# A change to a kernel

A Trainium2 kernel in Tile for eight cores. Each change is traced through the code before it is run; then its result is given, and at the end why.

## The inputs

From the reference program:

~~~python
kernel_name = 'mk_conv_seq_d1_conv_nchw512_372756'
_drawn_inputs = setup_float32
def setup_float32(seed: int = 0):
    np.random.seed(seed)
    _w = jnp.asarray
    def _rec_inputs():
        import jax
        import jax.numpy as jnp
        _gk = jax.random.key(0)
        x = 7.22e-05 + 1 * jax.random.normal(jax.random.fold_in(_gk, 1), (16, 512, 32, 32), jnp.float32)
        return x
    x = _rec_inputs()
    def _L0_conv_setup():
        import jax, jax.numpy as jnp
        import numpy as np
        NUM_GROUPS = 32
        EPS = 1e-06
        NUM_HEADS = 8
        def group_norm32(x, gamma, beta):
            b, c, h, w = x.shape
            xf = x.astype(jnp.float32).reshape(b, NUM_GROUPS, -1)
            mean = xf.mean(axis=-1, keepdims=True)
            var = xf.var(axis=-1, keepdims=True)
            xn = ((xf - mean) * jax.lax.rsqrt(var + EPS)).reshape(b, c, h, w)
            xn = xn * gamma[None, :, None, None] + beta[None, :, None, None]
            return xn.astype(x.dtype)
        key = jax.random.key(0)
        ks = jax.random.split(key, 4)
        b, c, h, w = (16, 512, 32, 32)
        x = jax.random.normal(ks[0], (b, c, h, w), dtype=jnp.float32)
        w_qkv = jax.random.normal(ks[1], (3 * c, c), dtype=jnp.float32) * (1.0 / np.sqrt(c))
        b_qkv = jnp.zeros((3 * c,), dtype=jnp.float32)
        w_proj = jax.random.normal(ks[2], (c, c), dtype=jnp.float32) * (1.0 / np.sqrt(c))
        b_proj = jnp.zeros((c,), dtype=jnp.float32)
        gamma = jnp.ones((c,), dtype=jnp.float32)
        beta = jnp.zeros((c,), dtype=jnp.float32)
        return {'x': x, 'w_qkv': w_qkv, 'b_qkv': b_qkv, 'w_proj': w_proj, 'b_proj': b_proj, 'gamma': gamma, 'beta': beta}
    _L0_conv_all = _L0_conv_setup()
    _L0_conv_in = {k: v for k, v in _L0_conv_all.items() if k in ('w_qkv', 'b_qkv', 'w_proj', 'b_proj', 'gamma', 'beta', )}
    del _L0_conv_all
    return {
        "x": x,
        "L0_conv_w_qkv": _L0_conv_in["w_qkv"],
        "L0_conv_b_qkv": _L0_conv_in["b_qkv"],
        "L0_conv_w_proj": _L0_conv_in["w_proj"],
        "L0_conv_b_proj": _L0_conv_in["b_proj"],
        "L0_conv_gamma": _L0_conv_in["gamma"],
        "L0_conv_beta": _L0_conv_in["beta"],
    }
def setup_float32(seed=0):
    import zlib
    import numpy as np
    out = dict(_drawn_inputs(seed))
    spreads = {'L0_conv_b_qkv': (0.0, 0.1),
     'L0_conv_b_proj': (0.0, 0.1),
     'L0_conv_gamma': (1.0, 0.2),
     'L0_conv_beta': (0.0, 0.1)}
    factors = {}
    for name, (base, spread) in spreads.items():
        noise = np.random.default_rng([zlib.crc32(name.encode()), seed]).standard_normal(out[name].shape)
        drawn = base * np.exp(spread * noise) if base else spread * noise
        out[name] = jnp.asarray(drawn.astype(out[name].dtype))
    for name, factor in factors.items():
        out[name] = (out[name] * factor).astype(out[name].dtype)
    return out
def setup_inputs():
    return {k: jnp.asarray(v).astype(jnp.bfloat16) for k, v in setup_float32(0).items()}
~~~

## The kernel

This version passes the check below.

~~~python
import concourse.bass as bass
import concourse.tile as tile
from concourse import mybir
from concourse.masks import make_identity
from concourse.libnrt import PhysicalAddress
from concourse.kernels.custom_comms.operand import get_peer_info
BF = mybir.dt.bfloat16
F32 = mybir.dt.float32
ACT = mybir.ActivationFunctionType
OP = mybir.AluOpType
ET = mybir.EngineType
L2P = {PhysicalAddress.from_phys(p).to_logical(): PhysicalAddress.from_phys(p) for p in range(128)}
NB = 2
NT = 4
HW = 1024
SCALE = 0.125
EPS = 1e-6
SLICES = {0: [(0, 512), (512, 512)], 1: [(0, 512), (512, 256), (768, 256)]}
def input_shard_spec():
    return {"x": (("core_a", "core_b", "hbm"), None, None, None)}
class Step:
    __slots__ = ("b", "si", "n0", "ns", "pair", "ms", "unit")
class Unit:
    __slots__ = ("b", "si", "n0", "ns", "pair", "steps", "idx", "ptiles")
def build_units():
    units = []
    for b in range(NB):
        combos = []
        if b == 0:
            for pair in range(4):
                for si, (n0, ns) in enumerate(SLICES[b]):
                    combos.append((si, n0, ns, pair))
        else:
            for si, (n0, ns) in enumerate(SLICES[b]):
                for pair in range(4):
                    combos.append((si, n0, ns, pair))
        for si, n0, ns, pair in combos:
            u = Unit()
            u.b, u.si, u.n0, u.ns, u.pair, u.idx = b, si, n0, ns, pair, len(units)
            u.steps = []
            u.ptiles = {}
            units.append(u)
    steps = []
    for u in units:
        per = 512 // u.ns
        for m0 in range(0, 8, per):
            s = Step()
            s.b, s.si, s.n0, s.ns, s.pair, s.unit = u.b, u.si, u.n0, u.ns, u.pair, u
            s.ms = list(range(m0, m0 + per))
            u.steps.append(len(steps))
            steps.append(s)
    return units, steps
def kernel(tc, ins, outs):
    nc = tc.nc
    out = outs[0]
    x, wqkv, bqkv = ins["x"], ins["L0_conv_w_qkv"], ins["L0_conv_b_qkv"]
    wproj, bproj = ins["L0_conv_w_proj"], ins["L0_conv_b_proj"]
    gamma, beta = ins["L0_conv_gamma"], ins["L0_conv_beta"]
    units, steps = build_units()
    pieces = [(b, si, n0, ns) for b in range(NB) for si, (n0, ns) in enumerate(SLICES[b])]
    land = {}
    for b, si, n0, ns in pieces:
        land[b, si] = nc.dram_tensor(f"land_{b}_{si}", [8, 128, NT * ns], BF)
    from contextlib import ExitStack
    with ExitStack() as st:
        def pool(name, bufs=1, **kw):
            return st.enter_context(tc.tile_pool(name=name, bufs=bufs, **kw))
        const = pool("const")
        psS = pool("psS", 2, space=bass.MemoryType.PSUM)
        psA = pool("psA", 2, space=bass.MemoryType.PSUM)
        psM = pool("psM", 2, space=bass.MemoryType.PSUM)
        ppool = pool("ppool", 20)
        work = pool("work", 2)
        opool = pool("opool", 3)
        xs = [const.tile([128, NT, HW], BF, name=f"x{b}") for b in range(NB)]
        xn = [const.tile([128, NT, HW], BF, name=f"xn{b}") for b in range(NB)]
        wT = const.tile([128, NT, 1536], BF, name="wT")
        wpT = const.tile([128, NT, 512], BF, name="wpT")
        qk = [[const.tile([128, 2, HW], BF, name=f"qk{b}_{p}") for p in range(4)] for b in range(NB)]
        vv = [[const.tile([128, 8, 65], BF, name=f"v{b}_{m}") for m in range(8)] for b in range(NB)]
        ident = const.tile([128, 128], BF, name="ident")
        gmat = const.tile([128, 128], F32, name="gmat")
        par = const.tile([24, 128], BF, name="par")
        parT = const.tile([128, 24], F32, name="parT")
        bvb = const.tile([128, 512], BF, name="bvb")
        rzall = const.tile([128, 128], F32, name="rzall")
        def xsrc(b, t):
            return x[b, t * 128:(t + 1) * 128].rearrange("p h w -> p (h w)")
        for t in range(NT):
            eng = nc.sync if t % 2 == 0 else nc.scalar
            eng.dma_start(out=xs[0][:, t], in_=xsrc(0, t))
        nc.scalar.dma_start(out=par[0:4], in_=gamma.rearrange("(t p) -> t p", p=128))
        nc.scalar.dma_start(out=par[4:8], in_=beta.rearrange("(t p) -> t p", p=128))
        nc.scalar.dma_start(out=par[8:12], in_=bproj.rearrange("(t p) -> t p", p=128))
        nc.scalar.dma_start(out=par[12:24], in_=bqkv.rearrange("(t p) -> t p", p=128))
        for k in range(NT):
            for o0, on in ((0, 512), (512, 512)):
                nc.sync.dma_start(out=wT[:, k, o0:o0 + on], in_=wqkv[o0:o0 + on, k * 128:(k + 1) * 128], transpose=True)
        for k in range(NT):
            nc.sync.dma_start(out=wT[:, k, 1024:1536], in_=wqkv[1024:1536, k * 128:(k + 1) * 128], transpose=True)
        for k in range(NT):
            nc.sync.dma_start(out=wpT[:, k, :], in_=wproj[:, k * 128:(k + 1) * 128], transpose=True)
        nc.scalar.dma_start(out=bvb[:], in_=bqkv[1024:1536].rearrange("(a n) -> a n", a=1).to_broadcast([128, 512]))
        for t in range(NT):
            nc.scalar.dma_start(out=xs[1][:, t], in_=xsrc(1, t))
        make_identity(nc, ident[:])
        nc.gpsimd.memset(gmat[:], 1.0 / 16)
        nc.gpsimd.affine_select(out=gmat[:].rearrange("p (g j) -> p g j", j=16), in_=gmat[:].rearrange("p (g j) -> p g j", j=16),
                                pattern=[[-16, 8], [0, 16]], compare_op=OP.is_ge, fill=0.0, base=0, channel_multiplier=1)
        nc.gpsimd.affine_select(out=gmat[:].rearrange("p (g j) -> p g j", j=16), in_=gmat[:].rearrange("p (g j) -> p g j", j=16),
                                pattern=[[16, 8], [0, 16]], compare_op=OP.is_ge, fill=0.0, base=15, channel_multiplier=-1)
        for b in range(NB):
            for m in range(8):
                nc.gpsimd.memset(vv[b][m][:, :, 64:65], 1.0)
        def mm_tile(shape, dtype, name):
            return psM.tile(shape, dtype, name=name, tag="mm")
        ptp = mm_tile([128, 24], BF, "ptp")
        nc.tensor.transpose(ptp[:], par[:], ident[0:24, 0:24])
        nc.vector.tensor_copy(parT[:], ptp[:])
        gT, bT, bpT, bqT = parT[:, 0:4], parT[:, 4:8], parT[:, 8:12], parT[:, 12:24]
        ab = [None, None]
        def stats(b):
            st2 = work.tile([128, NT, 2], F32, name="st2")
            for t in range(NT):
                if b == 0 and t == 3:
                    junk = work.tile([128, HW], BF, name="junk")
                    sums = work.tile([128, 2], F32, name="sums")
                    nc.scalar.activation(junk[:], xs[b][:, t], ACT.Identity, accum_out=sums[:, 0:1])
                    nc.scalar.activation(junk[:], xs[b][:, t], ACT.Square, accum_out=sums[:, 1:2])
                    nc.vector.tensor_scalar(st2[:, t], sums[:], 1.0 / HW, None, op0=OP.mult)
                else:
                    bs = work.tile([128, 2, 6], F32, name="bs")
                    for h in range(2):
                        nc.vector.bn_stats(bs[:, h], xs[b][:, t, h * 512:(h + 1) * 512])
                    mv = work.tile([128, 2], F32, name="mv")
                    nc.vector.bn_aggr(mv[:], bs[:].rearrange("p a f -> p (a f)"))
                    nc.vector.tensor_copy(st2[:, t, 0:1], mv[:, 0:1])
                    nc.vector.scalar_tensor_tensor(st2[:, t, 1:2], mv[:, 0:1], mv[:, 0:1], mv[:, 1:2], op0=OP.mult, op1=OP.add)
            gp = mm_tile([128, NT, 2], F32, "gp")
            nc.tensor.matmul(gp[:].rearrange("p t k -> p (t k)"), gmat[:], st2[:].rearrange("p t k -> p (t k)"), start=True, stop=True)
            gs = work.tile([128, NT, 2], F32, name="gs")
            nc.vector.tensor_copy(gs[:], gp[:])
            var = work.tile([128, NT], F32, name="var")
            nc.vector.tensor_tensor(var[:], gs[:, :, 0], gs[:, :, 0], op=OP.mult)
            nc.vector.tensor_tensor(var[:], gs[:, :, 1], var[:], op=OP.subtract)
            nc.vector.tensor_scalar(var[:], var[:], 0.0, EPS, op0=OP.max, op1=OP.add)
            lnv = work.tile([128, NT], F32, name="lnv")
            nc.scalar.activation(lnv[:], var[:], ACT.Ln)
            nc.scalar.activation(lnv[:], lnv[:], ACT.Exp, scale=-0.5)
            a = work.tile([128, NT], F32, name="a")
            bb = work.tile([128, NT], F32, name="bb")
            nc.vector.tensor_tensor(a[:], lnv[:], gT, op=OP.mult)
            nc.vector.tensor_tensor(bb[:], gs[:, :, 0], a[:], op=OP.mult)
            nc.vector.tensor_tensor(bb[:], bT, bb[:], op=OP.subtract)
            for t in range(NT):
                if b == 0 and t == 2:
                    nc.scalar.activation(xn[b][:, t], xs[b][:, t], ACT.Identity, bias=bb[:, t:t + 1], scale=a[:, t:t + 1])
                elif b == 0 and t < 3:
                    nc.vector.tensor_scalar(xn[b][:, t], xs[b][:, t], a[:, t:t + 1], bb[:, t:t + 1], op0=OP.mult, op1=OP.add)
                else:
                    nc.gpsimd.tensor_scalar(xn[b][:, t], xs[b][:, t], a[:, t:t + 1], bb[:, t:t + 1], op0=OP.mult, op1=OP.add)
        stats(0)
        def f_qk(b, pair, which, half):
            def go():
                ps = mm_tile([128, 512], F32, "qkps")
                ot = which * 4 + pair
                for k in range(NT):
                    nc.tensor.matmul(ps[:], wT[:, k, ot * 128:(ot + 1) * 128], xn[b][:, k, half * 512:(half + 1) * 512],
                                     start=(k == 0), stop=(k == NT - 1))
                nc.vector.tensor_scalar(qk[b][pair][:, which, half * 512:(half + 1) * 512], ps[:], bqT[:, ot:ot + 1], None, op0=OP.add)
            return go
        def f_v(b, m):
            def go():
                ps = mm_tile([128, 512], F32, "vps")
                for k in range(NT):
                    nc.tensor.matmul(ps[:], xn[b][:, k, m * 128:(m + 1) * 128], wT[:, k, 1024:1536],
                                     start=(k == 0), stop=(k == NT - 1))
                nc.vector.tensor_tensor(vv[b][m][:, :, 0:64], ps[:].rearrange("p (h d) -> p h d", d=64),
                                        bvb[:].rearrange("p (h d) -> p h d", d=64), op=OP.add)
            return go
        o_tiles = {}
        oT_tiles = {}
        avs = {}
        zoff = [0]
        def f_av(u, e, j):
            nt = u.ns // 128
            def go():
                if j == 0:
                    avs[u.idx, e] = psA.tile([128, nt, 65], F32, name="av", tag="av")
                av = avs[u.idx, e]
                for m in range(8):
                    pt, off = u.ptiles[m]
                    nc.tensor.matmul(av[:, j], pt[:, e, off + j * 128: off + (j + 1) * 128], vv[u.b][m][:, u.pair * 2 + e, :],
                                     start=(m == 0), stop=(m == 7))
                if j == nt - 1:
                    z0 = zoff[0]
                    zoff[0] += nt
                    rz = rzall[:, z0:z0 + nt]
                    nc.vector.reciprocal(rz, av[:, :, 64])
                    if e == 0:
                        o_tiles[u.idx] = opool.tile([128, nt, 128], BF, name="o", tag="o")
                    nc.vector.tensor_tensor(o_tiles[u.idx][:, :, e * 64:(e + 1) * 64], av[:, :, 0:64],
                                            rz.rearrange("p (n a) -> p n a", a=1).to_broadcast([128, nt, 64]), op=OP.mult)
            return go
        def f_tr(u):
            nt = u.ns // 128
            def go():
                key = (u.b, u.si)
                if key not in oT_tiles:
                    oT_tiles[key] = opool.tile([128, 4, u.ns], BF, name=f"oT{u.ns}", tag="oT")
                tp = mm_tile([128, u.ns], BF, "trps")
                for j in range(nt):
                    nc.tensor.transpose(tp[:, j * 128:(j + 1) * 128], o_tiles[u.idx][:, j], ident[:])
                nc.vector.tensor_copy(oT_tiles[key][:, u.pair], tp[:])
            return go
        y_tiles = {}
        def f_proj(b, si, n0, ns, ct):
            def go():
                key = (b, si)
                if ct == 0:
                    y_tiles[key] = opool.tile([128, NT, ns], BF, name=f"y{ns}", tag="y")
                ps = mm_tile([128, ns], F32, "pjps")
                for k in range(NT):
                    nc.tensor.matmul(ps[:], wpT[:, k, ct * 128:(ct + 1) * 128], oT_tiles[key][:, k], start=(k == 0), stop=(k == NT - 1))
                nc.vector.scalar_tensor_tensor(y_tiles[key][:, ct], ps[:], bpT[:, ct:ct + 1], xs[b][:, ct, n0:n0 + ns], op0=OP.add, op1=OP.add)
                if ct == NT - 1:
                    send(b, si, n0, ns)
            return go
        piece_no = {(b, si): i for i, (b, si, _, _) in enumerate(pieces)}
        cc = st.enter_context(tc.collective(replica_groups=[list(range(8))], shared_outs=[l[:] for l in land.values()], sems=len(pieces)))
        first = [True]
        def send(b, si, n0, ns):
            recv = cc.sems[piece_no[b, si]]
            y = y_tiles[b, si]
            ld = land[b, si]
            for arm in tc.SwitchCoreId(engines=[ET.Pool, ET.SP], n=128):
                r = arm.logical % 8
                base = arm.logical - r
                if r != 0:
                    pi = get_peer_info(arm.pa, L2P[base])
                    cc.remote_dma(ld[r], y[:].rearrange("p t n -> p (t n)"), remote_sem=recv, pid=pi.peer_pid,
                                  routing_id=pi.peer_routing_id, dma_engine_mask=pi.peer_dma_mask)
                else:
                    if first[0]:
                        cc.wait_entry_barrier(synchronizes=[])
                    tot = sum(bin(get_peer_info(L2P[base + q], arm.pa).peer_dma_mask).count("1") for q in range(1, 8))
                    nc.sync.dma_start(out=out[b].rearrange("(t p) h w -> p t (h w)", p=128)[:, :, n0:n0 + ns], in_=y[:])
                    cc.wait_inc(recv, tot, acquire=[ld[:]])
                    for q in range(1, 8):
                        nc.sync.dma_start(out=out[q * 2 + b].rearrange("(t p) h w -> p t (h w)", p=128)[:, :, n0:n0 + ns],
                                          in_=ld[q].rearrange("p (t n) -> p t n", t=NT))
            first[0] = False
        MM = 0.263
        fill = []
        nsteps = len(steps)
        first_unit = {}
        for u in units:
            first_unit.setdefault((u.b, u.pair), u.steps[0])
        bstart = {0: 0, 1: min(u.steps[0] for u in units if u.b == 1)}
        order = 0
        def add(rel, dl, cost, fn):
            fill.append([rel, dl, len(fill), cost, fn])
        for b in range(NB):
            for pair in range(4):
                if b == 0 and pair == 0:
                    continue
                dl = first_unit[b, pair] - 2
                for half in range(2):
                    for which in (1, 0):
                        add(0 if b == 0 else 30, dl - (3 - (half * 2 + 1 - which)), 4 * MM, f_qk(b, pair, which, half))
            for m in range(8):
                add(0 if b == 0 else 30, bstart[b] + 8 - (7 - m), 4 * MM, f_v(b, m))
        lastu = {}
        for u in units:
            lastu[u.b, u.si] = u
            end = u.steps[-1] + 1
            nt = u.ns // 128
            n = len(u.steps)
            for e in range(2):
                for j in range(nt):
                    i = e * nt + j
                    add(end, end + (i * n) // (2 * nt), 8 * 65 / 512 * MM, f_av(u, e, j))
            add(end + n + 1, end + n + 2, nt * 0.066, f_tr(u))
        for (b, si), u in lastu.items():
            end = u.steps[-1] + 1
            n = len(u.steps)
            for ct in range(4):
                add(end + n + 3, end + n + 6 + 4 * ct, 4 * MM * u.ns / 512, f_proj(b, si, u.n0, u.ns, ct))
        S = {}
        def emit_qk(s):
            stp = steps[s]
            t = psS.tile([128, 2, 512], F32, name="s", tag="s")
            S[s] = t
            for i, m in enumerate(stp.ms):
                for e in range(2):
                    q = qk[stp.b][stp.pair]
                    nc.tensor.matmul(t[:, e, i * stp.ns:(i + 1) * stp.ns], q[64 * e:64 * e + 64, 1, m * 128:(m + 1) * 128],
                                     q[64 * e:64 * e + 64, 0, stp.n0:stp.n0 + stp.ns], start=True, stop=True)
        def emit_exp(s):
            stp = steps[s]
            p = ppool.tile([128, 2, 512], BF, name="p", tag="p")
            nc.scalar.activation(p[:], S[s][:], ACT.Exp, scale=SCALE)
            for i, m in enumerate(stp.ms):
                stp.unit.ptiles[m] = (p, i * stp.ns)
        total = sum(f[3] for f in fill)
        pace = total / nsteps * 1.02
        with tc.manual_schedule(engines={ET.PE}):
            for half in range(2):
                for which in (1, 0):
                    f_qk(0, 0, which, half)()
            emit_qk(0)
            acc = 0.0
            for s in range(nsteps):
                if s + 1 < nsteps:
                    emit_qk(s + 1)
                emit_exp(s)
                if s == 12:
                    stats(1)
                while True:
                    avail = [f for f in fill if f[0] <= s]
                    if not avail:
                        break
                    f = min(avail, key=lambda f: (f[1], f[2]))
                    if f[1] > s and acc >= pace * (s + 1):
                        break
                    fill.remove(f)
                    f[4]()
                    acc += f[3]
            for f in sorted(fill, key=lambda f: (f[1], f[2])):
                f[4]()
~~~

## The check

Each version is built for the chip and then run in the instruction-level simulator with its race detector on. The run must end, and the outputs must be finite and agree with the reference within bounds. A version can fail by a data race, a semaphore race, a deadlock, NaN or inf, wrong values, a read of memory that it has not written, or a refusal by the build. The simulator fills memory that was never written with NaN and refuses most reads of bytes that still belong to an earlier tile. Tile gives a tile its slot at its first write; tiles of one tag take their slots in the order in which the code first writes them, while other ready work may be reordered; a deadlock over slots is found when the kernel is built. The race detector takes semaphore waits and drains, with what follows from them, as order. Queue order serves between TensorE's matmuls and transposes, except in the row-tile case below; on another engine it does not order a compute instruction's write after an earlier compute instruction's read, whatever the distance. It also counts as data races, when nothing orders them, two engines on one PSUM bank and 32-partition quadrant, reads included; two matmuls from different row tiles of one tiling mode into one bank and quadrant; and two Pool instructions in which different Q7 cores both read or both write the same 16 partitions, the cores being counted from each operand's start partition. A wait on an engine's compute instruction covers its earlier compute instructions. Most reads of SBUF or PSUM bytes last written under another tensor's name are refused, padding included.

## Change 1, to the kernel above

~~~diff
--- before.py
+++ after.py
@@ -26,14 +26,9 @@
     units = []
     for b in range(NB):
         combos = []
-        if b == 0:
+        for si, (n0, ns) in enumerate(SLICES[b]):
             for pair in range(4):
-                for si, (n0, ns) in enumerate(SLICES[b]):
-                    combos.append((si, n0, ns, pair))
-        else:
-            for si, (n0, ns) in enumerate(SLICES[b]):
-                for pair in range(4):
-                    combos.append((si, n0, ns, pair))
+                combos.append((si, n0, ns, pair))
         for si, n0, ns, pair in combos:
             u = Unit()
             u.b, u.si, u.n0, u.ns, u.pair, u.idx = b, si, n0, ns, pair, len(units)
@@ -67,7 +62,7 @@
             return st.enter_context(tc.tile_pool(name=name, bufs=bufs, **kw))
         const = pool("const")
         psS = pool("psS", 2, space=bass.MemoryType.PSUM)
-        psA = pool("psA", 2, space=bass.MemoryType.PSUM)
+        psA = pool("psA", 1, space=bass.MemoryType.PSUM)
         psM = pool("psM", 2, space=bass.MemoryType.PSUM)
         ppool = pool("ppool", 20)
         work = pool("work", 2)
@@ -87,22 +82,20 @@
         def xsrc(b, t):
             return x[b, t * 128:(t + 1) * 128].rearrange("p h w -> p (h w)")
         for t in range(NT):
-            eng = nc.sync if t % 2 == 0 else nc.scalar
-            eng.dma_start(out=xs[0][:, t], in_=xsrc(0, t))
-        nc.scalar.dma_start(out=par[0:4], in_=gamma.rearrange("(t p) -> t p", p=128))
-        nc.scalar.dma_start(out=par[4:8], in_=beta.rearrange("(t p) -> t p", p=128))
-        nc.scalar.dma_start(out=par[8:12], in_=bproj.rearrange("(t p) -> t p", p=128))
-        nc.scalar.dma_start(out=par[12:24], in_=bqkv.rearrange("(t p) -> t p", p=128))
+            nc.sync.dma_start(out=xs[0][:, t], in_=xsrc(0, t))
+        nc.gpsimd.dma_start(out=par[0:4], in_=gamma.rearrange("(t p) -> t p", p=128))
+        nc.gpsimd.dma_start(out=par[4:8], in_=beta.rearrange("(t p) -> t p", p=128))
+        nc.gpsimd.dma_start(out=par[8:12], in_=bproj.rearrange("(t p) -> t p", p=128))
+        nc.gpsimd.dma_start(out=par[12:24], in_=bqkv.rearrange("(t p) -> t p", p=128))
         for k in range(NT):
-            for o0, on in ((0, 512), (512, 512)):
-                nc.sync.dma_start(out=wT[:, k, o0:o0 + on], in_=wqkv[o0:o0 + on, k * 128:(k + 1) * 128], transpose=True)
+            nc.sync.dma_start(out=wT[:, k, 0:1024], in_=wqkv[0:1024, k * 128:(k + 1) * 128], transpose=True)
         for k in range(NT):
             nc.sync.dma_start(out=wT[:, k, 1024:1536], in_=wqkv[1024:1536, k * 128:(k + 1) * 128], transpose=True)
         for k in range(NT):
             nc.sync.dma_start(out=wpT[:, k, :], in_=wproj[:, k * 128:(k + 1) * 128], transpose=True)
-        nc.scalar.dma_start(out=bvb[:], in_=bqkv[1024:1536].rearrange("(a n) -> a n", a=1).to_broadcast([128, 512]))
-        for t in range(NT):
-            nc.scalar.dma_start(out=xs[1][:, t], in_=xsrc(1, t))
+        nc.sync.dma_start(out=bvb[:], in_=bqkv[1024:1536].rearrange("(a n) -> a n", a=1).to_broadcast([128, 512]))
+        nc.sync.dma_start(out=xs[1][:], in_=x[1].rearrange("(t p) h w -> p t (h w)", p=128))
+        st.enter_context(tc.manual_schedule(engines={ET.PE, ET.DVE, ET.Activation, ET.Pool}))
         make_identity(nc, ident[:])
         nc.gpsimd.memset(gmat[:], 1.0 / 16)
         nc.gpsimd.affine_select(out=gmat[:].rearrange("p (g j) -> p g j", j=16), in_=gmat[:].rearrange("p (g j) -> p g j", j=16),
@@ -119,23 +112,24 @@
         nc.vector.tensor_copy(parT[:], ptp[:])
         gT, bT, bpT, bqT = parT[:, 0:4], parT[:, 4:8], parT[:, 8:12], parT[:, 12:24]
         ab = [None, None]
-        def stats(b):
-            st2 = work.tile([128, NT, 2], F32, name="st2")
-            for t in range(NT):
-                if b == 0 and t == 3:
+        st2s = [const.tile([128, NT, 2], F32, name=f"st2_{b}") for b in range(NB)]
+        abt = [const.tile([128, 2, NT], F32, name=f"ab{b}") for b in range(NB)]
+        def stat_tile(b, t):
+            def go():
+                if b == 0 and t == 1:
                     junk = work.tile([128, HW], BF, name="junk")
-                    sums = work.tile([128, 2], F32, name="sums")
-                    nc.scalar.activation(junk[:], xs[b][:, t], ACT.Identity, accum_out=sums[:, 0:1])
-                    nc.scalar.activation(junk[:], xs[b][:, t], ACT.Square, accum_out=sums[:, 1:2])
-                    nc.vector.tensor_scalar(st2[:, t], sums[:], 1.0 / HW, None, op0=OP.mult)
-                else:
-                    bs = work.tile([128, 2, 6], F32, name="bs")
-                    for h in range(2):
-                        nc.vector.bn_stats(bs[:, h], xs[b][:, t, h * 512:(h + 1) * 512])
-                    mv = work.tile([128, 2], F32, name="mv")
-                    nc.vector.bn_aggr(mv[:], bs[:].rearrange("p a f -> p (a f)"))
-                    nc.vector.tensor_copy(st2[:, t, 0:1], mv[:, 0:1])
-                    nc.vector.scalar_tensor_tensor(st2[:, t, 1:2], mv[:, 0:1], mv[:, 0:1], mv[:, 1:2], op0=OP.mult, op1=OP.add)
+                    nc.scalar.activation(junk[:], xs[b][:, t], ACT.Identity, scale=1.0 / HW, accum_out=st2s[b][:, t, 0:1])
+                    nc.scalar.activation(junk[:], xs[b][:, t], ACT.Square, scale=1.0 / 32, accum_out=st2s[b][:, t, 1:2])
+                    return
+                bs = work.tile([128, 2, 6], F32, name="bs")
+                for h in range(2):
+                    nc.vector.bn_stats(bs[:, h], xs[b][:, t, h * 512:(h + 1) * 512])
+                nc.vector.bn_aggr(st2s[b][:, t], bs[:].rearrange("p a f -> p (a f)"))
+                mt = st2s[b][:, t, 0:1]
+                nc.vector.scalar_tensor_tensor(st2s[b][:, t, 1:2], mt, mt, st2s[b][:, t, 1:2], op0=OP.mult, op1=OP.add)
+            return go
+        def stat_fin(b):
+            st2 = st2s[b]
             gp = mm_tile([128, NT, 2], F32, "gp")
             nc.tensor.matmul(gp[:].rearrange("p t k -> p (t k)"), gmat[:], st2[:].rearrange("p t k -> p (t k)"), start=True, stop=True)
             gs = work.tile([128, NT, 2], F32, name="gs")
@@ -144,29 +138,40 @@
             nc.vector.tensor_tensor(var[:], gs[:, :, 0], gs[:, :, 0], op=OP.mult)
             nc.vector.tensor_tensor(var[:], gs[:, :, 1], var[:], op=OP.subtract)
             nc.vector.tensor_scalar(var[:], var[:], 0.0, EPS, op0=OP.max, op1=OP.add)
-            lnv = work.tile([128, NT], F32, name="lnv")
-            nc.scalar.activation(lnv[:], var[:], ACT.Ln)
-            nc.scalar.activation(lnv[:], lnv[:], ACT.Exp, scale=-0.5)
-            a = work.tile([128, NT], F32, name="a")
-            bb = work.tile([128, NT], F32, name="bb")
-            nc.vector.tensor_tensor(a[:], lnv[:], gT, op=OP.mult)
-            nc.vector.tensor_tensor(bb[:], gs[:, :, 0], a[:], op=OP.mult)
-            nc.vector.tensor_tensor(bb[:], bT, bb[:], op=OP.subtract)
-            for t in range(NT):
-                if b == 0 and t == 2:
-                    nc.scalar.activation(xn[b][:, t], xs[b][:, t], ACT.Identity, bias=bb[:, t:t + 1], scale=a[:, t:t + 1])
-                elif b == 0 and t < 3:
-                    nc.vector.tensor_scalar(xn[b][:, t], xs[b][:, t], a[:, t:t + 1], bb[:, t:t + 1], op0=OP.mult, op1=OP.add)
-                else:
-                    nc.gpsimd.tensor_scalar(xn[b][:, t], xs[b][:, t], a[:, t:t + 1], bb[:, t:t + 1], op0=OP.mult, op1=OP.add)
-        stats(0)
+            rstd = work.tile([128, NT], F32, name="rstd")
+            ri = rstd[:].bitcast(mybir.dt.int32)
+            nc.vector.tensor_scalar(ri, var[:].bitcast(mybir.dt.int32), 1, None, op0=OP.logical_shift_right)
+            nc.vector.tensor_scalar(ri, ri, -1, 0x5F3759DF, op0=OP.mult, op1=OP.add)
+            tmp = work.tile([128, NT], F32, name="tmp")
+            for _ in range(3):
+                nc.vector.tensor_tensor(tmp[:], rstd[:], rstd[:], op=OP.mult)
+                nc.vector.scalar_tensor_tensor(tmp[:], tmp[:], -0.5, var[:], op0=OP.mult, op1=OP.mult)
+                nc.vector.scalar_tensor_tensor(rstd[:], tmp[:], 1.5, rstd[:], op0=OP.add, op1=OP.mult)
+            a, bb = abt[b][:, 0], abt[b][:, 1]
+            nc.vector.tensor_tensor(a, rstd[:], gT, op=OP.mult)
+            nc.vector.tensor_tensor(bb, gs[:, :, 0], a, op=OP.mult)
+            nc.vector.tensor_tensor(bb, bT, bb, op=OP.subtract)
+        def xnorm(b, t):
+            a, bb = abt[b][:, 0], abt[b][:, 1]
+            if b == 0 and t == 1:
+                nc.scalar.activation(xn[b][:, t], xs[b][:, t], ACT.Identity, bias=bb[:, t:t + 1], scale=a[:, t:t + 1])
+            elif b == 0:
+                nc.vector.tensor_scalar(xn[b][:, t], xs[b][:, t], a[:, t:t + 1], bb[:, t:t + 1], op0=OP.mult, op1=OP.add)
+            else:
+                nc.gpsimd.tensor_scalar(xn[b][:, t], xs[b][:, t], a[:, t:t + 1], bb[:, t:t + 1], op0=OP.mult, op1=OP.add)
+        for t in range(NT):
+            stat_tile(0, t)()
+        stat_fin(0)
+        for t in (0, 2, 3, 1):
+            xnorm(0, t)
+        KORD = (0, 2, 3, 1)
         def f_qk(b, pair, which, half):
             def go():
                 ps = mm_tile([128, 512], F32, "qkps")
                 ot = which * 4 + pair
-                for k in range(NT):
+                for k in KORD:
                     nc.tensor.matmul(ps[:], wT[:, k, ot * 128:(ot + 1) * 128], xn[b][:, k, half * 512:(half + 1) * 512],
-                                     start=(k == 0), stop=(k == NT - 1))
+                                     start=(k == KORD[0]), stop=(k == KORD[-1]))
                 nc.vector.tensor_scalar(qk[b][pair][:, which, half * 512:(half + 1) * 512], ps[:], bqT[:, ot:ot + 1], None, op0=OP.add)
             return go
         def f_v(b, m):
@@ -186,20 +191,25 @@
             nt = u.ns // 128
             def go():
                 if j == 0:
-                    avs[u.idx, e] = psA.tile([128, nt, 65], F32, name="av", tag="av")
+                    avs[u.idx, e] = psA.tile([128, 2, 512], F32, name="av", tag="av")
                 av = avs[u.idx, e]
                 for m in range(8):
                     pt, off = u.ptiles[m]
-                    nc.tensor.matmul(av[:, j], pt[:, e, off + j * 128: off + (j + 1) * 128], vv[u.b][m][:, u.pair * 2 + e, :],
-                                     start=(m == 0), stop=(m == 7))
+                    for r in range(2):
+                        nc.tensor.matmul(av[:, r, j * 65:(j + 1) * 65], pt[64 * r:64 * r + 64, e, off + j * 128: off + (j + 1) * 128],
+                                         vv[u.b][m][64 * r:64 * r + 64, u.pair * 2 + e, :], start=(m == 0), stop=(m == 7))
                 if j == nt - 1:
                     z0 = zoff[0]
                     zoff[0] += nt
                     rz = rzall[:, z0:z0 + nt]
-                    nc.vector.reciprocal(rz, av[:, :, 64])
+                    os = work.tile([128, nt, 65], F32, name="os", tag="os")
+                    osf = os[:].rearrange("p n d -> p (n d)")
+                    nc.vector.tensor_copy(osf, av[:, 0, 0:nt * 65])
+                    nc.vector.tensor_tensor(osf, osf, av[:, 1, 0:nt * 65], op=OP.add)
+                    nc.vector.reciprocal(rz, os[:, :, 64])
                     if e == 0:
                         o_tiles[u.idx] = opool.tile([128, nt, 128], BF, name="o", tag="o")
-                    nc.vector.tensor_tensor(o_tiles[u.idx][:, :, e * 64:(e + 1) * 64], av[:, :, 0:64],
+                    nc.vector.tensor_tensor(o_tiles[u.idx][:, :, e * 64:(e + 1) * 64], os[:, :, 0:64],
                                             rz.rearrange("p (n a) -> p n a", a=1).to_broadcast([128, nt, 64]), op=OP.mult)
             return go
         def f_tr(u):
@@ -252,14 +262,16 @@
             first[0] = False
         MM = 0.263
         fill = []
+        avq = []
+        other = {}
         nsteps = len(steps)
         first_unit = {}
         for u in units:
             first_unit.setdefault((u.b, u.pair), u.steps[0])
         bstart = {0: 0, 1: min(u.steps[0] for u in units if u.b == 1)}
-        order = 0
         def add(rel, dl, cost, fn):
             fill.append([rel, dl, len(fill), cost, fn])
+        B1REL = 32
         for b in range(NB):
             for pair in range(4):
                 if b == 0 and pair == 0:
@@ -267,9 +279,10 @@
                 dl = first_unit[b, pair] - 2
                 for half in range(2):
                     for which in (1, 0):
-                        add(0 if b == 0 else 30, dl - (3 - (half * 2 + 1 - which)), 4 * MM, f_qk(b, pair, which, half))
+                        late = 8 if (b == 0 and half == 1 and which == 0) else 0
+                        add(0 if b == 0 else B1REL, dl + late - (0 if late else 3 - (half * 2 + 1 - which)), 4 * MM, f_qk(b, pair, which, half))
             for m in range(8):
-                add(0 if b == 0 else 30, bstart[b] + 8 - (7 - m), 4 * MM, f_v(b, m))
+                add(0 if b == 0 else B1REL, bstart[b] + 7 - (7 - m), 4 * MM, f_v(b, m))
         lastu = {}
         for u in units:
             lastu[u.b, u.si] = u
@@ -278,14 +291,12 @@
             n = len(u.steps)
             for e in range(2):
                 for j in range(nt):
-                    i = e * nt + j
-                    add(end, end + (i * n) // (2 * nt), 8 * 65 / 512 * MM, f_av(u, e, j))
-            add(end + n + 1, end + n + 2, nt * 0.066, f_tr(u))
-        for (b, si), u in lastu.items():
-            end = u.steps[-1] + 1
-            n = len(u.steps)
-            for ct in range(4):
-                add(end + n + 3, end + n + 6 + 4 * ct, 4 * MM * u.ns / 512, f_proj(b, si, u.n0, u.ns, ct))
+                    avq.append((end, n, len(avq), u, f_av(u, e, j), e == 1 and j == nt - 1))
+        for t in range(NT):
+            other.setdefault(12 + 3 * t, []).append(stat_tile(1, t))
+        other.setdefault(25, []).append(lambda: stat_fin(1))
+        for t in range(NT):
+            other.setdefault(26, []).append(lambda t=t: xnorm(1, t))
         S = {}
         def emit_qk(s):
             stp = steps[s]
@@ -302,29 +313,45 @@
             nc.scalar.activation(p[:], S[s][:], ACT.Exp, scale=SCALE)
             for i, m in enumerate(stp.ms):
                 stp.unit.ptiles[m] = (p, i * stp.ns)
-        total = sum(f[3] for f in fill)
-        pace = total / nsteps * 1.02
-        with tc.manual_schedule(engines={ET.PE}):
-            for half in range(2):
-                for which in (1, 0):
-                    f_qk(0, 0, which, half)()
-            emit_qk(0)
-            acc = 0.0
-            for s in range(nsteps):
-                if s + 1 < nsteps:
-                    emit_qk(s + 1)
-                emit_exp(s)
-                if s == 12:
-                    stats(1)
-                while True:
-                    avail = [f for f in fill if f[0] <= s]
-                    if not avail:
-                        break
-                    f = min(avail, key=lambda f: (f[1], f[2]))
-                    if f[1] > s and acc >= pace * (s + 1):
-                        break
-                    fill.remove(f)
-                    f[4]()
-                    acc += f[3]
-            for f in sorted(fill, key=lambda f: (f[1], f[2])):
+        def emit_av(s):
+            k = 0
+            while avq and avq[0][0] <= s and (k == 0 or (k == 1 and s - avq[0][2] > avq[0][1]) or s >= nsteps):
+                _, n, i, u, fn, last = avq.pop(0)
+                fn()
+                k += 1
+                if last:
+                    add(s + 1, s + 2, u.ns // 128 * 0.066, f_tr(u))
+                    if lastu[u.b, u.si] is u:
+                        for ct in range(4):
+                            add(s + 2, s + 5 + 2 * ct, 4 * MM * u.ns / 512, f_proj(u.b, u.si, u.n0, u.ns, ct))
+        total = sum(f[3] for f in fill) + 16.8 + 4.2
+        pace = total / nsteps * 1.01
+        GROUP = 2 * 4 * MM
+        for half in range(2):
+            for which in (1, 0):
+                f_qk(0, 0, which, half)()
+        emit_qk(0)
+        acc = 0.0
+        for s in range(nsteps):
+            if s + 1 < nsteps:
+                emit_qk(s + 1)
+            emit_exp(s)
+            emit_av(s)
+            for fn in other.pop(s, []):
+                fn()
+            go = acc + GROUP * 0.99 <= pace * (s + 1)
+            goal = pace * (s + 1)
+            while True:
+                avail = [f for f in fill if f[0] <= s]
+                if not avail:
+                    break
+                f = min(avail, key=lambda f: (f[1], f[2]))
+                if f[1] > s and (not go or acc >= goal):
+                    break
+                go = True
+                fill.remove(f)
                 f[4]()
+                acc += f[3]
+        emit_av(nsteps)
+        for f in sorted(fill, key=lambda f: (f[1], f[2])):
+            f[4]()
~~~

### Trace

**Step 1. Hunks in order.**
- `build_units`: both batches now iterate slice outer, pair inner.
- `psA`: `bufs` 2 to 1.
- Loads: `xs[0]`, `bvb` and `xs[1]` go on sync, `par` on gpsimd. The first 1024 rows of `wqkv` are one transpose per `k`.
- `manual_schedule` on PE, DVE, Activation and Pool, entered on the stack `st`.
- `stats` is split into `stat_tile`, `stat_fin` and `xnorm`. New const tiles `st2s`, `abt`. Ln/Exp is replaced by an integer guess and three Newton steps.
- `f_qk`: k order `KORD`.
- `f_av`: `av` is [128, 2, 512] F32, two 64-row matmuls per m, joined in a new tile `os`.
- Scheduler: `avq`, `other`, `emit_av`, new release steps and deadlines.

**Step 2. PSUM.** `psS` tile [128, 2, 512] F32 is 4096 B, two banks; two slots make 4. `psA` is 4096 B, two banks, one slot: 2. `psM` has two slots of one bank: 2. The total is 8 of 8, so it fits.

**Step 3. Row tiles in `f_av`.** Do the two row tiles meet in one bank? The target is `av[:, r, j * 65:(j + 1) * 65]`; r=0 starts at byte 0, r=1 at byte 2048, so each row tile has its own bank. For nt=4 the last j writes columns 195..259, below 512. The slot repeats with the same r in the same bank. `emit_qk` likewise ties e to bank e.

Does `start=(m == 0)` of j=1 hurt j=0? The Trainium skill, page "PSUM", says such a start clears the bank's bits and not its data. The group of j=0 ended at m=7 before j=1 opens, so its data stay. Operands: lhsT [64, 128], rhs [64, 65], both from partition 64r. Adding the two halves gives, for each m, the sum over its 128 tokens.

**Step 4. Evacuation.** `tensor_copy(osf, av[:, 0, 0:nt * 65])` reads only written columns. The add has `osf` in SBUF and one PSUM input, which VectorE permits. `os[:, :, 64]` is the row sum. `rzall` use: b=0 gives 8 units × 2 × 4 = 64; b=1 gives 4×2×4 + 8×2×2 = 64; together 128, the exact width.

**Step 5. Does one `psA` slot deadlock under program order?** The av of (u, e=1) first writes after the evacuation of e=0 stands in DVE order, because `avq` is popped in order and the evacuation follows j = nt−1 at once. DVE's earlier work depends only on work already emitted. The slot always frees.

**Step 6. `ppool`, 20 slots.** Steps: 8×8 + 4×8 + 8×4 = 128. `avq` has 64 + 32 + 32 = 128 entries. At s=8 entry 0 pops; entry 1 would need 8−1 > 8, false. So entry i pops at s=i+8. Unit u's last entry, 8u+7, pops at s=8u+15; its first slot is wanted again at step 8u+20. That is safe.

First 256 unit: steps 96..99, entries 96..99. At s=104: 96, then 104−97=7 > 4, so 97. At s=105: 98, 99. At s=106: 100, 101. At s=107: 102 only, since 107−103=4. After that there is one per step at lag 5. At s=127 entry 122 pops; `emit_av(128)` takes 123..127. Nothing is left over, and the final fill loop emits the added `f_tr` and `f_proj`.

**Step 7. Are operands written before they are read in program order?** `f_v(0, m)` has deadline m, so all are forced by s=7; the first av is at s=8. Batch 1: deadlines 64..71, first av at 72 or later. `f_qk(0, 1)`: dl=6, k and first q half at 3, 4, 5, needed by `emit_qk(8)` in trip 7. The late q half: dl 6+8=14, needed at step 40 since slice 1 now starts at 32. Pair 3: late dl 30, needed at step 56. Batch 1 pair 0: 59..62 at most, needed in trip 63. `xnorm(1, t)` is emitted at s=26, before release step 32; `stat_tile(1, t)` at 12, 15, 18, 21 and `stat_fin(1)` at 25.

`f_proj` is added only with the last unit of a slice, deadlines s+5 and on; that unit's `f_tr` is s+2, earlier pairs' no larger. `len(fill)` is no longer a monotone tie-break, but no ordered pair shares a deadline. The order of `f_tr(18)` and `f_tr(19)` at the tail is free.

**Step 8. `opool` slots.** `f_tr` is forced within two steps of the last av. In the fast stretch the o tiles begin at s=104, 106, 110; three slots are enough. At the tail, entries 119 (s=124) and later leave at most two untransposed. `oT` and `y` advance piece by piece.

**Step 9. `psS`, `psM`.** `emit_qk(s+1)` reuses the slot of s−1, whose exp is already emitted. Each `mm` tile is read by DVE in the same closure that fills it. Neither cycles.

**Step 10. Statistics.** The ACT path: Identity at 1/1024 sums to the mean; Square at 1/32 sums x²/1024. The DVE path: `bn_aggr` writes mean and variance into `st2s[b][:, t]`, then mean² + var overwrites column 1. Each element is written before the `gmat` matmul reads it.

**Step 11. Reciprocal root.** The shift is by bit pattern: the Trainium skill, page on DVE scalar operands and raw-bit mode, says shifts are exact there. Then `ri * -1 + 0x5F3759DF` runs in fp32, so about 1.6e9 is rounded to a unit near 128. Is the guess ruined? A bit error near 2^7 against a 2^23 mantissa is about 1e-5 relative, far below the guess's own few percent. The result is positive, without overflow. Newton: `tmp = -0.5·y²·v`, `y = (tmp + 1.5)·y`, the right form; three rounds reach fp32 level. var is near 1, at least EPS.

**Step 12. `KORD`.** Start at k=0, stop at k=1, the last in (0, 2, 3, 1). `f_v` keeps 0..3. Both are complete sums.

**Step 13. Loads.** `xs[1]` from `(t p) h w -> p t (h w)` matches the old per-t layout. The transposes all stay on sync, one stream, with 1024 rows a multiple of 16. The skill does not say that 1024 columns in one transpose exceed a limit. `par` on gpsimd is a plain copy into disjoint rows.

**Step 14. Pool order and sends.** Could Pool block needed work behind a send? The first slice's last av pops at s=39, and its projections have deadlines 44..50; `xnorm(1, t)` stands at 26. After that Pool carries only sends. Peers' sends do not need core 0's later work. The collective enters inside the manual schedule and leaves before it. How the builder treats `SwitchCoreId` on Pool there is not shown.

**Step 15. SBUF.** The growth is `os`, 2 × 1040 B, and small const tiles; the whole is roughly 175 KiB, so room remains.

**Step 16. Weighing.** No fault was found. The riskiest access is the pair of row-tiled matmuls into `av`, closed by `av[:, r, ...]` with 512 F32 per r, one bank each. The remaining doubts are the integer tensor_scalar immediates and the switch under manual Pool order. The forecast is a pass.

Verdict before the run: it passes the check (chance of passing: 80 in 100).

### Result

The version passed the check.

## Why change 1 passed

A near version deadlocked:

~~~text
concourse.bass_interp.DeadlockException: Deadlock detected!
Tile av_3398 (needed by I-3399, InstMatmult from kernel.py::199) is waiting for a slot of tag 'av' (without tag= or offset=, a tile's tag is its name) of pool 'psA' (bufs=1); all of that tag's slots are held by av_3381.
If the tiles on a line above must be live at the same time, raise bufs= for their tag or give some of them another tag.
Core 0, ins I-3400, InstMatmult from kernel.py::199 deadlocked waiting for instruction I-3399, InstMatmult from kernel.py::199 to start in instruction I-3400
[cut]
~~~

From that version to this one (the hunks that bear on the fault; one other is left out):

~~~diff
--- before.py
+++ after.py
@@ -263,5 +263,5 @@
         MM = 0.263
         fill = []
-        avsched = {}
+        avq = []
         other = {}
         nsteps = len(steps)
@@ -292,12 +292,5 @@
             for e in range(2):
                 for j in range(nt):
-                    at = end + e * (n // 2) + min(j, n // 2 - 2)
-                    avsched.setdefault(at, []).append(f_av(u, e, j))
-            add(end + n, end + n + 1, nt * 0.066, f_tr(u))
-        for (b, si), u in lastu.items():
-            end = u.steps[-1] + 1
-            n = len(u.steps)
-            for ct in range(4):
-                add(end + n + 1, end + n + 4 + 3 * ct, 4 * MM * u.ns / 512, f_proj(b, si, u.n0, u.ns, ct))
+                    avq.append((end, n, len(avq), u, f_av(u, e, j), e == 1 and j == nt - 1))
         for t in range(NT):
             other.setdefault(12 + 3 * t, []).append(stat_tile(1, t))
@@ -321,5 +314,16 @@
             for i, m in enumerate(stp.ms):
                 stp.unit.ptiles[m] = (p, i * stp.ns)
-        total = sum(f[3] for f in fill)
+        def emit_av(s):
+            k = 0
+            while avq and avq[0][0] <= s and (k == 0 or (k == 1 and s - avq[0][2] > avq[0][1]) or s >= nsteps):
+                _, n, i, u, fn, last = avq.pop(0)
+                fn()
+                k += 1
+                if last:
+                    add(s + 1, s + 2, u.ns // 128 * 0.066, f_tr(u))
+                    if lastu[u.b, u.si] is u:
+                        for ct in range(4):
+                            add(s + 2, s + 5 + 2 * ct, 4 * MM * u.ns / 512, f_proj(u.b, u.si, u.n0, u.ns, ct))
+        total = sum(f[3] for f in fill) + 16.8 + 4.2
         pace = total / nsteps * 1.01
         GROUP = 2 * 4 * MM
@@ -333,6 +337,5 @@
                 emit_qk(s + 1)
             emit_exp(s)
-            for fn in avsched.pop(s, []):
-                fn()
+            emit_av(s)
             for fn in other.pop(s, []):
                 fn()
@@ -350,7 +353,5 @@
                 f[4]()
                 acc += f[3]
-        for at in sorted(avsched):
-            for fn in avsched[at]:
-                fn()
+        emit_av(nsteps)
         for f in sorted(fill, key=lambda f: (f[1], f[2])):
             f[4]()
~~~

The weakest place is the single slot of tag `av` (`psA`, `bufs=1`) under hand-fixed PE order. An `av` tile gives up its slot only after its matmuls for every `j` and the DVE evacuation at `j == nt - 1`, so all its matmuls must stand in PE order before the next tile's first.

The near version filed each piece under `at = end + e * (n // 2) + min(j, n // 2 - 2)`. Where slices change from 512 to 256 columns, two units meet. The last 512 unit (steps 88 to 95, `end` 96) puts e=1 at 100, 101, 102, 102. The first 256 unit (steps 96 to 99, `end` 100) puts both e=0 pieces at 100. So one `j` opens the slot, then another tile's matmul asks for it, while the holder's remaining `j` stand behind it on PE.

The message fits: between `av_3381` and `av_3398` lie ids for sixteen instructions, the 8 × 2 matmuls of one `j`. The pair of units is likely, since the message does not name them.

Here `avq` is filled by unit, e and j, and `emit_av` takes only `avq.pop(0)`. No second tile can start before the first is evacuated, at the 512-to-256 change either. The deciding rule comes from the code and the message; the build stopped, so nothing reaches a chip.

The trace in hindsight. The forecast was right. Step 5 decided it: `avq` is popped in order and evacuation follows the last `j`.

Step 6 is false in "At s=104: 96, then 104−97=7 > 4, so 97", "At s=105: 98, 99" and "At s=106: 100, 101". At s=103 entry 95 pops, then 96, since its `end` is 100 and 103−96=7 exceeds 4. Then 97 and 98 go at 104, 99 and 100 at 105, and only 101 at 106. Entry 122 at s=127 stands, so the conclusion survives.

Step 13's doubt about the 1024-row transpose and step 14's about `SwitchCoreId` under manual Pool order rested on unprinted builder behaviour. The pass settles both for build and simulator; a chip was not run.

To carry over. When a one-slot tag is used under a hand-fixed engine order, list the emission order where unit lengths change, and check that every instruction of one tile, up to its last reader, precedes the next tile's first write.
